# A change to a kernel

A Trainium2 kernel in raw Bass. Each change is traced through the code before it is run; then its result is given, and at the end why.

## The inputs

The reference program's inputs, by name, type and shape:

~~~text
x: float32 [16, 128, 128]
ctx_1024: float32 [16, 128, 128]
L0_xattn_Wq: float32 [128, 128]
L0_xattn_bq: float32 [128]
L0_xattn_Wk: float32 [128, 128]
L0_xattn_bk: float32 [128]
L0_xattn_Wv: float32 [128, 128]
L0_xattn_bv: float32 [128]
L0_xattn_Wo: float32 [128, 128]
L0_xattn_bo: float32 [128]
L0_ffn_Wqkv: float32 [6, 128, 3072]
L0_ffn_q_scale: float32 [6, 64]
L0_ffn_k_scale: float32 [6, 64]
L0_ffn_Wo: float32 [6, 1024, 128]
L0_ffn_ln_g: float32 [6, 128]
L0_ffn_ln_b: float32 [6, 128]
L0_ffn_W1: float32 [6, 128, 682]
L0_ffn_b1: float32 [6, 682]
L0_ffn_W2: float32 [6, 341, 128]
L0_ffn_b2: float32 [6, 128]
L1_xattn_Wq_c: float32 [128, 128]
L1_xattn_bq_c: float32 [128]
L1_xattn_Wk_s: float32 [128, 128]
L1_xattn_bk_s: float32 [128]
L1_xattn_Wv_s: float32 [128, 128]
L1_xattn_bv_s: float32 [128]
L1_xattn_Wq_s: float32 [128, 128]
L1_xattn_bq_s: float32 [128]
L1_xattn_Wk_c: float32 [128, 128]
L1_xattn_bk_c: float32 [128]
L1_xattn_Wv_c: float32 [128, 128]
L1_xattn_bv_c: float32 [128]
L1_xattn_Wg: float32 [128, 256]
L1_xattn_bg: float32 [128]
L1_ffn_wqkv: float32 [2, 128, 1536]
L1_ffn_q_scale: float32 [2, 64]
L1_ffn_k_scale: float32 [2, 64]
L1_ffn_wo: float32 [2, 512, 128]
L1_ffn_ln_g: float32 [2, 128]
L1_ffn_ln_b: float32 [2, 128]
L1_ffn_w1: float32 [2, 128, 682]
L1_ffn_b1: float32 [2, 682]
L1_ffn_w2: float32 [2, 341, 128]
L1_ffn_b2: float32 [2, 128]
~~~

## The kernel

This version passes the check below. Parts that the changes do not touch are left out, as marked.

~~~python
from contextlib import ExitStack
import numpy as np
import concourse.bass as bass
from concourse import mybir
ALU = mybir.AluOpType
ACT = mybir.ActivationFunctionType
F32 = mybir.dt.float32
I32 = mybir.dt.int32
BF16 = mybir.dt.bfloat16
AX = mybir.AxisListType
P = 128
NB = 16
TOK = NB * P
BLK = 512
NBLK = TOK // BLK
HU = 8
DH = 64
# ... lines 18 to 20 left out
EPS = 1e-5
QK_SCALE = 8.0
MAGIC = float(0x5F3759DF)
MASKED = -1e30
NSQ = 9
# ... lines 26 to 32 stand in the diff
    t = np.arange(P, dtype=np.float32)
    freqs = t[:, None] * inv_freq[None, :]
    base = (half + np.float32(0.4 * DH)) / np.float32(1.4 * DH)
# ... lines 36 to 50 left out
def build(nc, A, out):
# ... lines 52 to 59 left out
    with ExitStack() as ctx:
        sb = lambda name, shape, dt=F32: ctx.enter_context(nc.sbuf_tensor(name, shape, dt))
        sem = lambda name: ctx.enter_context(nc.semaphore(name))
        bank = [ctx.enter_context(nc.psum_tensor(f"bank{i}", [P, BLK], F32)) for i in range(8)]
        bank4 = [b[:].rearrange("p (a n) -> p a n", a=4) for b in bank]
# ... lines 65 to 91 left out
        arena = sb("arena", [P, 49 * BLK])
        raw_x, raw_c, cen, dev = (arena[:, i * TOK:(i + 1) * TOK] for i in range(4))
        slot = lambda i: arena[:, i * BLK:(i + 1) * BLK]
        quads = lambda a: a.rearrange("p (h t) -> p h t", h=4)
        x_q, x_k, x_v = (arena[:, (4 + i) * TOK:(5 + i) * TOK] for i in range(3))
        x_km = [quads(slot(28 + i)) for i in range(2)]
        x_vm = [quads(slot(30 + i)) for i in range(2)]
        x_p = [[quads(slot(32 + 2 * t + i)) for i in range(2)] for t in range(4)]
        x_pt = [quads(slot(40 + t)) for t in range(4)]
        x_rec, x_o = slot(44)[:, 0:P], slot(44)[:, P:2 * P]
        x_mx = [sb(f"x_mx{i}", [P, XH]) for i in range(2)]
        y_qk = [quads(slot(18 + i)) for i in range(2)]
        y_v, y_pt = quads(slot(20)), quads(slot(21))
        y_p = [quads(slot(22 + i)) for i in range(2)]
        y_o = [slot(30 + i) for i in range(2)]
        y_d, y_e, y_m = slot(32)[:, 0:256], slot(33)[:, 0:256], slot(34)[:, 0:256]
        g_cen = [slot(45 + i) for i in range(2)]
        g_sq = [slot(47 + i) for i in range(2)]
        half = lambda a, h: a[:, 256 * h:256 * h + 256]
        o_st = [slot(45 + k) for k in range(NBLK)]
        heads = lambda a: a.rearrange("p (h d) -> p h d", h=HU)
        hs = [[sb(f"hs{i}{j}", [P, P]) for j in range(4)] for i in range(2)]
# ... lines 114 to 126 stand in the diff
        hid = [slot(42 + c) for c in range(3)]
        fx = sb("fx", [P, 4, P])
        fx_f = fx[:].rearrange("p b t -> p (b t)")
# ... lines 130 to 150 left out
        ld_c, ld_xw, ld_yw = sem("ld_c"), sem("ld_xw"), sem("ld_yw")
        ld_x = [sem(f"ld_x{k}") for k in range(NBLK)]
        ld_qkv, ld_rot, ld_wo, ld_ff = sem("ld_qkv"), sem("ld_rot"), sem("ld_wo"), sem("ld_ff")
        c_pool = sem("c_pool")
        io_ps, io_dve, in_act = sem("io_ps"), sem("io_dve"), sem("in_act")
        out_st = sem("out_st")
        LN = {n: sem("ln_" + n) for n in "mean cen sq var bc xn".split()}
        ln_rsqrt = sem("ln_rsqrt")
        FF = {n: sem("ff_" + n) for n in "x in tok st mv rstd bc xn aff up ge gelu hid y z outer".split()}
        XP = {n: sem("xp_" + n) for n in "p act dve".split()}
        V_READY, Q_READY, K_READY, BQ_READY, BO_READY, MASKS_READY = (1, 2, 5, 7), (3, 4, 6, 8), (2, 3, 4, 5), 1, 6, 13
        YP = {n: sem("yp_" + n) for n in "w we q1 q2 qk1 qk2 v ve s sm ex sc pt pte o oe di x1 g ge gt".split()}
        X0 = {n: sem("x0_" + n) for n in "km vm s mx0 mx1 mx2 mx3 ex0 ex1 ex2 ex3 pt0 pt1 pt2 pt3 pe0 pe1 pe2 pe3 vs n y res".split()}
        UNIT = "v ve aq ak mq mk qt kt qte kte o oe y res".split()
        BANK = "mx ex ri dv pt pte".split()
        AT = {n: [sem(f"at_{n}{i}") for i in range(2)] for n in UNIT}
# ... lines 167 to 173 stand in the diff
                  dict(net=1, lo=96, hi=112, per_layer=8, layer0=6, depth=2, inner=512, pre="L1_ffn_",
                       Wqkv="wqkv", Wo="wo", W1="w1", W2="w2")]
        def layer_of(ph, p):
# ... lines 177 to 180 left out
        def nth(i, p):
            return p + 1 if i == 0 else p + 1 - PHASES[1]["lo"]
# ... lines 183 to 186 left out
        def at(eng, sem_, n):
            if n > 0:
                eng.wait_ge(sem_, n)
# ... lines 190 to 194 left out
            g, c = divmod(t - first, steps)
            f = 4 * ph["layer0"] + g
            return c, f if g < groups else -1, f - 1 if 1 <= g <= groups else -1
# ... lines 198 to 203 stand in the diff
            if k == 1:
                return nc.vector.tensor_scalar(y0.bitcast(I32), s_.bitcast(I32), -0.5, MAGIC, ALU.mult, ALU.add)
            if k in (2, 6):
# ... lines 207 to 217 left out
        def pe_mean(k, o, src):
            nc.tensor.matmul(bank[o][:], mean_w[:], src[:, k * BLK:(k + 1) * BLK], start=True, stop=True
# ... lines 220 to 231 left out
        def act_square(act, m, k):
            b = slice(k * BLK, (k + 1) * BLK)
            act.wait_ge(LN["cen"], m * 4 + (k + 1))
            nc.scalar.activation(dev[:, b], cen[:, b], ACT.Square).then_inc(LN["sq"], 1)
        def dve_centre(dve, m, k, o, src):
            b = slice(k * BLK, (k + 1) * BLK)
            dve.wait_ge(LN["mean"], m * 4 + (k + 1))
            nc.vector.tensor_tensor(cen[:, b], src[:, b], bank[o][:], ALU.subtract).then_inc(LN["cen"], 1)
        def rsqrt(dve, i, before, var_sem, T, o, b0, b1_, at_):
# ... lines 241 to 247 left out
            ins = inverse_root(i, lt_s[:, c], lt_a[:, c], lt_b[:, c], lt_y[0][:, c], lt_y[1][:, c], rstd[:, c])
            ins.then_inc(T, 1)
        def dve_normalise(dve, m, k, o, dst):
            b = slice(k * BLK, (k + 1) * BLK)
            dve.wait_ge(LN["bc"], m * 4 + (k + 1))
            nc.vector.tensor_tensor(dst[:, b], cen[:, b], bank[o][:], ALU.mult).then_inc(LN["xn"], 1)
# ... lines 254 to 278 left out
        def x_exponents(act, t, b):
            if t % 2 == 0:
                act.wait_ge(X0["mx%d" % t], b + 1)
                at(act, X0["pt%d" % t], b - 1)
                for r in range(4):
                    ins = nc.scalar.activation(x_p[t][b % 2][:, r, :], bank4[t][:, r, :], ACT.Exp,
                                               bias=x_mx[b % 2][:, 4 * t + r:4 * t + r + 1])
            else:
                act.wait_ge(X0["mx%d" % t], 2 * b + 2)
                ins = nc.scalar.activation(x_p[t][b % 2], x_p[t][b % 2], ACT.Exp)
            ins.then_inc(X0["ex%d" % t], 1)
        def x_row_max(dve, t, b):
            dve.wait_ge(X0["s"], 2 * b + (2 if t < 2 else 1))
            dst = x_mx[b % 2][:, 4 * t:4 * t + 4]
            if t % 2 == 0:
                at(dve, X0["ex%d" % t], b - 1)
                nc.vector.tensor_reduce(dst, bank4[t], AX.X, ALU.max, negate=True).then_inc(X0["mx%d" % t], 1)
            else:
                at(dve, X0["mx%d" % t], 2 * b)
                nc.vector.tensor_reduce(dst, bank4[t], AX.X, ALU.max).then_inc(X0["mx%d" % t], 1)
# ... lines 299 to 305 left out
        def _(sp):
            def load_tokens(k):
                for dst, name in ((raw_x, "x"), (raw_c, "ctx_1024")):
                    sp.dma_start(quads(group(dst, k)), A[name][4 * k:4 * k + 4].rearrange("b t d -> t b d")).then_inc(ld_x[k], 16)
# ... lines 310 to 398 left out
            def shifted_batch(ph, p):
                for i in range(1 if ph["net"] == 0 else 2):
# ... lines 401 to 408 left out
                    dst = hs[i][p % 4]
                    sp.dma_start(dst[0:DH, :], zb[0:DH, b, :]).then_inc(AT["hs"][i][p % 2], 16)
                    sp.dma_start(dst[DH:P, 1:P], zb[DH:P, b, 0:P - 1]).then_inc(AT["hs"][i][p % 2], 16)
            def shifted_group(ph, s):
# ... lines 413 to 418 left out
                if ph["net"] == 0:
                    sp.wait_ge(AT["res"][0], 4 * g + 4)
                else:
                    for i in range(2):
                        sp.wait_ge(AT["res"][i], nth(i, ph["lo"] + 2 * g + 1))
                at(sp, FF["in"] if ph["net"] == 0 else FF["tok"], f)
                b = 4 * (g % 4)
                sp.dma_start(fx[0:DH, :, :], zb[0:DH, b:b + 4, :]).then_inc(FF["x"], 16)
# ... lines 427 to 438 stand in the diff
                for s in range(lo, hi + 8):
                    if ph["net"] == 0 and lo <= s - 2 < hi:
                        turned_values(0, s - 2)
                    if s + 1 < hi:
# ... lines 443 to 446 left out
                    if ph["net"] == 0 and lo <= s - 2 < hi:
# ... lines 448 to 456 left out
            sp_phase(PHASES[0])
            next_weights(7)
            sp_phase(PHASES[1])
            sp.wait_ge(FF["tok"], 31)
            for h in range(2):
                for i in range(2):
                    sp.wait_ge(AT["res"][i], nth(i, 110 + h))
# ... lines 464 to 469 left out
            for h in range(2):
                sp.wait_ge(in_act, 2 * NBLK + h)
                sp.dma_start(out[12 + 2 * h:14 + 2 * h].rearrange("b t d -> t b d"),
                             half(o_st[3], h).rearrange("p (b d) -> p b d", b=2)).then_inc(out_st, 16)
            sp.wait_ge(out_st, 16 * (NBLK + 1))
        @block.tensor
        def _(pe):
            def turn_tokens(k):
                pe.wait_ge(ld_x[k], 48 if k == 0 else 32)
                for src, o in ((raw_x, 0), (raw_c, 1)):
# ... lines 480 to 503 left out
            def x_scores(g, b):
# ... lines 505 to 511 left out
                for t in (2 * g, 2 * g + 1):
                    rows = slice(32 * t, 32 * t + 32)
# ... lines 514 to 521 left out
            def x_values(b):
# ... lines 523 to 526 left out
                for o, w in ((0, x_vm[b % 2]), (1, v_mask)):
                    for r in range(4):
                        for t in range(4):
                            rows = slice(32 * t, 32 * t + 32)
# ... lines 531 to 538 left out
            def x_step(s):
# ... lines 540 to 544 left out
                if s == 6:
                    pe.wait_ge(X0["res"], s - 2)
                    g_mean(pe, 0, 0, 7)
                if s == 7:
                    pe.wait_ge(X0["res"], s - 2)
                    g_var(pe, 0, 0, 7)
                if s == 8:
                    pe.wait_ge(X0["res"], s - 2)
# ... lines 553 to 577 left out
            def pe_phase(ph):
                lo, hi, inner, ni = ph["lo"], ph["hi"], ph["inner"], ph["net"]
                live = lambda p: lo <= p < hi
                def project_in(i, p, part, o, name):
                    w, off = layer_of(ph, p) % 2, part * inner + (512 * i if ni == 0 else 0)
                    src = hs[i if ni else 0][p % 4]
# ... lines 584 to 601 left out
                def scores(i, p):
                    pe.wait_ge(AT["qte"][i], p + 1)
                    pe.wait_ge(AT["kte"][i], p + 1)
                    for q in range(0, P, DH):
                        for g in range(2):
                            rows = slice(DH * g, DH * g + DH)
                            nc.tensor.matmul(bank[3 + g][q:q + DH, :], ident_b[rows, rows], mask_b[1][rows, q // DH], start=True, stop=False)
                    for j in range(4):
                        for q in range(0, P, DH):
                            first, last = P * j, P * j + q + DH
                            for g in range(2):
                                rows = slice(DH * g, DH * g + DH)
                                mm = nc.tensor.matmul(bank[3 + g][q:q + DH, first:last], q_t[i][rows, P * j + q:P * j + q + DH],
                                                      k_t[i][rows, first:last], start=False, stop=j == 3)
                    mm.then_inc(AT["s"], 1)
                def scores_all(i, p):
# ... lines 618 to 620 left out
                    pe.wait_ge(AT["kte"][i], p + 1)
                    for q in range(0, P, 32):
                        for g in range(2):
                            rows = slice(DH * g, DH * g + DH)
                            own = ident_b[rows, DH * g + q % DH:DH * g + q % DH + 32]
                            nc.tensor.matmul(bank[3 + g][q:q + 32, 0:256], own, mask_b[0][rows, q // DH], start=True, stop=False)
                    pieces = [(0, 0, 32), (32, 0, 64), (64, 32, 64), (96, 64, 64)]
                    for j in range(4):
                        for q, key, n in pieces:
                            for g in range(2):
                                rows = slice(DH * g, DH * g + DH)
                                mm = nc.tensor.matmul(bank[3 + g][q:q + 32, DH * j:DH * j + n],
                                                      q_t[i][rows, P * j + q:P * j + q + 32], k_t[i][rows, P * j + key:P * j + key + n],
                                                      start=False, stop=j == 3)
                    mm.then_inc(AT["s"], 1)
                def probs_all(i, p):
                    pe.wait_ge(AG["dv"][i][0], p + 1)
                    for j in range(4):
                        mm = nc.tensor.transpose(bank4[5 + i][:, j, :], pb[i][0][p % 2][:, j * P:(j + 1) * P], ident[:])
# ... lines 640 to 654 stand in the diff
                    pe.wait_ge(AG["dv"][i][g], nth(g, p))
                    for h in range(4):
                        mm = nc.tensor.transpose(bank4[5 + g][:, h, :], pb[i][g][p % 2][:, h * P:(h + 1) * P], ident[:])
                    mm.then_inc(AG["pt"][i][g], 1)
                def values(i, p):
                    pe.wait_ge(AT["ve"][i], p + 1)
                    for g in range(2):
                        pe.wait_ge(AG["pte"][i][g], nth(g, p))
# ... lines 663 to 669 stand in the diff
                    w = layer_of(ph, p) % 2
                    if (p - lo) % ph["per_layer"] == 0:
                        pe.wait_ge(ld_wo, loaded(layer_of(ph, p) + 1, 6, 4))
                    for i in units:
                        pe.wait_ge(AT["oe"][i], p + 1)
                    n = 4 * len(units)
                    for k in range(n):
                        i, j = units[k // 4], k % 4
                        mm = nc.tensor.matmul(bank4[7][:, 0, :], wo[w][:, i, j, :] if ni == 0 else wo[w][:, j // 2, j % 2, :],
                                              o_t[i][:, j * P:(j + 1) * P], start=(k == 0), stop=(k == n - 1))
# ... lines 680 to 735 left out
                def group_norm(s, slot_):
                    n = (s + 1) // 2
                    if s % 2 == 1 and slot_ == 0:
# ... lines 739 to 741 left out
                        pe.wait_ge(X0["res"], 4 * n + 4)
# ... lines 743 to 793 left out
                def step_0(s):
# ... lines 795 to 804 left out
                        queries(0, s)
                    if s == 0:
                        x_step(NB + 1)
# ... lines 808 to 821 stand in the diff
                        if live(s - 2):
                            at(pe, AT["qte"][1], s - 1)
                        elif live(s - 3):
# ... lines 825 to 828 left out
                        at(pe, AG["ex"][0][1], s - 1)
                        scores_all(1, s - 2)
# ... lines 831 to 839 stand in the diff
                        keys(1, s)
                        at(pe, AT["sqq"], un(0, s))
                        queries(1, s)
                    if live(s - 3):
# ... lines 844 to 850 stand in the diff
                        pe.wait_ge(AT["sqk"], un(1, hi - 1))
                        for k in range(2):
                            pe.wait_ge(FF["outer"], k + 1)
                            g_mean(pe, 4 + k, k, k)
                    if s == hi + 1:
                        for k in range(2):
                            g_broadcast(pe, 4 + k, k, k)
                    if live(s - 1):
                        if live(s - 3):
                            at(pe, AT["oe"][1], s - 2)
                        elif live(s - 2):
                            at(pe, AT["kte"][1], s - 1)
                        turn(0, s - 1, 1, "mk", "kt")
                    if live(s - 2):
# ... lines 865 to 869 left out
                        if live(s - 3):
                            at(pe, AT["res"][0], s - 2)
                        else:
                            at(pe, AT["ve"][0], s - 1)
                        project_in(1, s - 2, 2, 7, "v")
                    feed_forward_0(s, 2)
                    if live(s - 1):
                        at(pe, AT["kte"][0], s)
# ... lines 878 to 882 left out
                        turn(1, s - 1, 0, "mq", "qt")
                        if live(s - 2):
# ... lines 885 to 897 stand in the diff
                            g_var(pe, 4 + k, k, k)
                def step_1(s):
# ... lines 900 to 903 left out
                    if live(s - 2):
                        if live(s - 3):
                            at(pe, AT["oe"][1], s - 2)
                        elif live(s - 4):
                            at(pe, AT["res"][1], nth(1, s - 4))
# ... lines 909 to 914 left out
                    if live(s - 1):
                        if live(s - 2):
                            at(pe, AG["pte"][0][0], nth(0, s - 2))
                        elif live(s - 3):
                            at(pe, AG["pte"][1][0], nth(0, s - 3))
                        turn(0, s - 1, 0, "mq", "qt")
                        if live(s - 2):
                            at(pe, AT["kte"][1], s - 1)
                        elif live(s - 3):
                            at(pe, AG["pte"][1][1], nth(1, s - 3))
                        turn(0, s - 1, 1, "mk", "kt")
                    feed_forward_1(s, 1)
                    if live(s - 2):
                        if live(s - 1):
                            at(pe, AT["kte"][0], s)
                        else:
                            at(pe, AT["kte"][1], s - 1)
# ... lines 932 to 994 left out
            def y_first_projections(p):
# ... lines 996 to 999 left out
                mm.then_inc(YP["q1"], 1)
# ... lines 1001 to 1006 left out
            def y_values_in(p):
                at(pe, YP["ve"], p)
                if p == 0:
                    pe.wait_ge(AT["res"][0], NLAYER * 12)
# ... lines 1011 to 1029 left out
            def y_outputs(p):
                pe.wait_ge(YP["pte"], p + 1)
                pe.wait_ge(YP["ve"], p + 1)
# ... lines 1033 to 1037 left out
            def y_gate(p):
                pe.wait_ge(YP["oe"], 2 * p + 2)
# ... lines 1040 to 1059 left out
            def half_mean(h, o):
                pe.wait_ge(FF["x"], 32 * (32 + h))
                nc.tensor.matmul(bank[o][:, 0:256], mean_w[:], half(fx_f, h), start=True, stop=True).then_inc(FF["in"], 1)
# ... lines 1063 to 1073 left out
            def half_in(h, part, c, o):
# ... lines 1075 to 1077 left out
                nc.tensor.matmul(bank[o][0:w, 0:256], w1[1][:, off:off + w], half(fxn, h), start=True, stop=True).then_inc(FF["up"], 1)
# ... lines 1079 to 1095 left out
            def tail(project_out):
                full_in(0, 1, 3)
                full_in(0, 2, 4)
                pe.wait_ge(AT["oe"][1], 112)
# ... lines 1100 to 1102 left out
                pe.wait_ge(AT["res"][0], nth(0, 111))
# ... lines 1104 to 1109 left out
                pe.wait_ge(AT["res"][1], nth(1, 111))
# ... lines 1111 to 1260 left out
        def _(act):
# ... lines 1262 to 1268 left out
            def context(k):
                act.wait_ge(io_ps, 2 * k + 2)
                nc.scalar.activation(group(ctx_t, k), bank[1 + 2 * (k % 2)][:], ACT.Copy).then_inc(in_act, 1)
            def x_values_in(k, n, o):
                act.wait_ge(XP["p"], n)
                nc.scalar.activation(group(x_v, k), bank[o][:], ACT.Copy).then_inc(XP["act"], 1)
# ... lines 1275 to 1279 left out
            def masks():
                act.wait_ge(ld_c, 80)
                nc.scalar.activation(ident_b[:], ident[:], ACT.Copy).then_inc(XP["act"], 1)
# ... lines 1283 to 1288 left out
            def x_probs(t, b):
                act.wait_ge(X0["pt%d" % t], b + 1)
                at(act, X0["vs"], b)
                nc.scalar.activation(x_pt[t], bank4[4 + t % 2], ACT.Copy).then_inc(X0["pe%d" % t], 1)
# ... lines 1293 to 1329 left out
            def gate_weights():
                act.wait_ge(ld_yw, 14 * 16)
                for g in range(2):
                    act.wait_ge(YP["w"], g + 1)
                    nc.scalar.activation(yw[:, 4 * g:4 * g + 4, :], bank4[3 + g], ACT.Copy).then_inc(YP["we"], 1)
                nc.scalar.activation(y_hb[:], yb[:, 6:7], ACT.Copy, scale=0.5).then_inc(YP["we"], 1)
            def act_phase(ph):
                lo, hi, ni = ph["lo"], ph["hi"], ph["net"]
                live = lambda p: lo <= p < hi
# ... lines 1339 to 1342 left out
                def turned(i, p, c):
                    act.wait_ge(AT["kt" if c else "qt"][i], p + 1)
                    at(act, AT["s"], un(i, p - 1))
                    nc.scalar.activation((k_t if c else q_t)[i], bank[5 + c][:], ACT.Copy
                                         ).then_inc(AT["kte" if c else "qte"][i], 1)
                def exponents(i, p, g):
                    act.wait_ge(AG["mx"][i][g], p + 1)
                    at(act, AG["pt"][i][g], nth(g, p - 2))
                    at(act, AG["ri"][i][g], nth(g, p - 2))
                    for j in range(4):
                        n = 4 * g + j
                        ins = nc.scalar.activation(pb[i][g][p % 2][:, j * P:(j + 1) * P], bank4[3 + g][:, j, :], ACT.Exp,
                                                   bias=amx[p % 2][:, i, n:n + 1],
                                                   accum_out=asum[p % 2][:, i, n:n + 1])
                    ins.then_inc(AG["ex"][i][g], 1)
                def exponents_all(i, p):
                    at(act, AG["pt"][i][0], p - 1)
                    at(act, AG["ri"][i][0], p - 1)
                    for g in range(2):
                        act.wait_ge(AG["mx"][i][g], p + 1)
                        for j in range(4):
                            h = 2 * j + g
                            ins = nc.scalar.activation(pb[i][0][p % 2][:, h * DH:(h + 1) * DH], bank[3 + g][:, j * DH:(j + 1) * DH],
                                                       ACT.Exp, bias=amx[p % 2][:, i, h:h + 1], accum_out=asum[p % 2][:, i, h:h + 1])
                        ins.then_inc(AG["ex"][i][g], 1)
                def probs_all(i, p):
                    act.wait_ge(AG["pt"][i][0], p + 1)
                    at(act, AT["o"][i], p)
                    nc.scalar.activation(pbt[i][0], bank[5 + i][:], ACT.Copy).then_inc(AG["pte"][i][0], 1)
                def probs(i, p, g):
                    act.wait_ge(AG["pt"][i][g], nth(g, p))
                    at(act, AT["o"][i], p)
# ... lines 1375 to 1394 stand in the diff
                    nc.scalar.activation(fcen, bank[2][:], ACT.Copy).then_inc(FF["tok"], 1)
                def ff_square(f):
# ... lines 1397 to 1399 left out
                def ff_affine(f):
                    if f % 4 == 0:
                        act.wait_ge(ld_ff, 192 * (f // 4 + 1))
                    if ni == 0:
# ... lines 1404 to 1407 left out
                    nc.scalar.activation(fxn, bank[2][:] if ni == 0 else fxn, ACT.Identity, scale=lnp[w][:, 0:1], bias=lnp[w][:, 1:2]
# ... lines 1409 to 1415 left out
                def step_0(s):
# ... lines 1417 to 1427 left out
                    if live(s - 1):
                        turned(0, s - 1, 0)
# ... lines 1430 to 1436 stand in the diff
                        ff_affine(f)
                    if live(s - 2):
# ... lines 1439 to 1442 left out
                    if live(s - 1) and not (c == 2 and f >= 0 and s < hi):
                        turned(0, s - 1, 1)
                    if s == hi:
                        for k in range(2):
                            g_square(act, 4 + k, k)
                    if live(s - 2):
                        if not (c == 2 and f >= 0 and s < hi):
                            probs_all(0, s - 2)
                        values(1, s - 2)
# ... lines 1452 to 1459 stand in the diff
                    c, f, before = ff_phase(ph, s)
                    if live(s - 3):
                        outputs(1, s - 3)
# ... lines 1463 to 1504 left out
            def y_project(p, a):
                act.wait_ge(YP["q1"], p + 1)
# ... lines 1507 to 1509 left out
            def y_values_in(p):
                act.wait_ge(YP["v"], p + 1)
                at(act, YP["o"], p)
                nc.scalar.activation(y_v, bank4[7], ACT.Copy).then_inc(YP["ve"], 1)
# ... lines 1514 to 1516 left out
            def y_probs(p):
                act.wait_ge(YP["pt"], p + 1)
                at(act, YP["o"], p)
                nc.scalar.activation(y_pt, bank4[4], ACT.Copy).then_inc(YP["pte"], 1)
            def y_outputs(p, a):
# ... lines 1522 to 1525 left out
                nc.scalar.activation(y_o[p % 2][:, 256 * a:256 * a + 256], bank[5][:, 256 * a:256 * a + 256], ACT.Identity,
                                     bias=yb[:, 4 + a:5 + a]).then_inc(YP["oe"], 1)
# ... lines 1528 to 1532 left out
            def output(k, o):
                act.wait_ge(io_ps, 2 * NBLK + k + 1)
                nc.scalar.activation(o_st[k], bank[o][:], ACT.Copy).then_inc(in_act, 1)
            def half_output(h, o):
                act.wait_ge(io_ps, 3 * NBLK + h)
                nc.scalar.activation(half(o_st[3], h), bank[o][:, 0:256], ACT.Copy).then_inc(in_act, 1)
            def half_square(h):
                act.wait_ge(FF["tok"], 32 + h)
                nc.scalar.activation(half(fsq, h), half(fcen, h), ACT.Square).then_inc(FF["st"], 1)
# ... lines 1542 to 1576 left out
            t1, outputs = act_phase(PHASES[1])
# ... lines 1578 to 1624 left out
        def _(pool):
# ... lines 1626 to 1631 left out
            def rotary_scales(layer):
# ... lines 1633 to 1637 left out
                for c in range(2):
                    nc.gpsimd.tensor_tensor(rot[w][:, 2 * c, :], rot_c[0 if layer < 6 else 1][:, 2 * c, :], qks[:, c, :], ALU.mult)
                    for a in range(2):
                        ins = nc.gpsimd.tensor_tensor(rot[w][:, 2 * c + 1, a * hd:(a + 1) * hd],
                                                      rot_c[0 if layer < 6 else 1][:, 2 * c + 1, a * hd:(a + 1) * hd],
                                                      qks[:, c, (1 - a) * hd:(2 - a) * hd], ALU.mult)
                ins.then_inc(rot_done, 1)
# ... lines 1645 to 1658 left out
            def pool_phase(ph):
                lo, hi, ni = ph["lo"], ph["hi"], ph["net"]
# ... lines 1661 to 1683 left out
                def divide(i, p, g):
                    pool.wait_ge(AG["ri"][i][g], nth(g, p))
# ... lines 1686 to 1731 left out
            def y_difference(p):
                pool.wait_ge(YP["oe"], 2 * p + 2)
# ... lines 1734 to 1736 left out
            def y_add(p):
                pool.wait_ge(YP["oe"], 2 * p + 1)
# ... lines 1739 to 1766 left out
        def _(dve):
# ... lines 1768 to 1788 left out
            def x_residual(b):
# ... lines 1790 to 1793 left out
                nc.vector.scalar_tensor_tensor(out=x, in0=bank4[7][:, 0, :], scalar=xbo[:, 0:1], in1=x,
                                               op0=ALU.add, op1=ALU.add).then_inc(X0["res"], 1)
# ... lines 1796 to 1826 left out
            def dve_phase(ph):
                lo, hi, ni = ph["lo"], ph["hi"], ph["net"]
                live = lambda p: lo <= p < hi
                def rotate(i, p, c):
# ... lines 1831 to 1836 left out
                    src = heads(bank[c][:])
                    nc.vector.tensor_tensor(heads(rc[i][c][p % 2]), src,
                                            r[:, 2 * c, :].unsqueeze(1).to_broadcast([P, HU, DH]), ALU.mult)
                    hd = DH // 2
                    for a in range(2):
                        dst = heads(rs[i][c])[:, :, a * hd:(a + 1) * hd]
                        ins = nc.vector.tensor_tensor(dst, src[:, :, (1 - a) * hd:(2 - a) * hd],
                                                      r[:, 2 * c + 1, a * hd:(a + 1) * hd].unsqueeze(1).to_broadcast([P, HU, hd]),
                                                      ALU.mult)
                    ins.then_inc(AT["rk" if c else "rq"], 1)
                def turned(p):
                    dve.wait_ge(AT["kt"][0], p + 1)
                    at(dve, AT["s"], un(0, p - 1))
                    nc.vector.tensor_copy(k_t[0], bank[6][:]).then_inc(AT["kte"][0], 1)
                def probs_all(p):
# ... lines 1852 to 1863 stand in the diff
                                            ).then_inc(AT["ssk" if c else "ssq"], 1)
                def newton(p, first, last):
                    for k in range(first, last):
                        if k == 0:
                            dve.wait_ge(AT["ssq"], un(1, p))
                            dve.wait_ge(AT["ssk"], un(1, p))
                            ins = nc.vector.tensor_scalar(n_s, ss[:], 1e-24, None, ALU.max)
                        else:
# ... lines 1872 to 1876 left out
                            ins = inverse_root(k, n_s, n_b, n_c, ny[0][:], ny[1][:], rnorm[p % 2][:])
                        ins.then_inc(nt, 1)
# ... lines 1879 to 1894 left out
                def row_sum(i, p, g):
                    dve.wait_ge(AG["ex"][i][g], p + 1)
                    at(dve, AG["dv"][i][g], nth(g, p - 2))
                    n = slice(4 * g, 4 * g + 4)
                    nc.vector.reciprocal(ainv[p % 2][:, i, n], asum[p % 2][:, i, n]).then_inc(AG["ri"][i][g], 1)
                def residual(i, p):
                    x = zb[:, batch_of(ph, p, i), :]
                    dve.wait_ge(AT["y"][i], nth(i, p))
                    nc.vector.tensor_tensor(x, bank4[7][:, 0, :], x, ALU.add).then_inc(AT["res"][i], 1)
                def ff_stats(f):
                    dve.wait_ge(FF["tok"], f + 1)
                    for j in range(4):
                        ins = nc.vector.bn_stats(f_st[:, j, :], ftok[:, j, :])
                    ins.then_inc(FF["st"], 1)
                def ff_aggregate(f):
                    dve.wait_ge(FF["st"], f + 1)
                    for j in range(4):
                        ins = nc.vector.bn_aggr(f_mv[:, j, :], f_st[:, j, :])
                    ins.then_inc(FF["mv"], 1)
# ... lines 1914 to 1916 left out
                def ff_newton(f):
                    for k in range(NSQ):
                        if k == 0:
                            dve.wait_ge(FF["mv"], f + 1)
                            var = f_mv[:, :, 1] if ni == 0 else bank[2][:, 0:8].rearrange("p (b a) -> p b a", a=2)[:, :, 0]
                            ins = nc.vector.tensor_scalar(f_s, var, EPS, None, ALU.add)
                        else:
                            dve.wait_ge(FF["rstd"], NSQ * f + k)
                            ins = inverse_root(k, f_s, f_b, f_c, fy[0][:], fy[1][:], fy[2][:])
                        ins.then_inc(FF["rstd"], 1)
# ... lines 1927 to 1997 left out
                def step_0(s):
                    if s == hi:
# ... lines 2000 to 2010 left out
                        sum_squares(0, s, 1)
                        sum_squares(0, s, 0)
# ... lines 2013 to 2019 stand in the diff
                    if live(s - 3):
                        residual(0, s - 3)
                    feed_forward_0(s, 1)
                    if s == hi:
                        for k in range(2):
                            g_centre(dve, 4 + k, k, k)
                    if s == hi + 1:
                        for k in range(2):
                            g_normalise(dve, 4 + k, k, k)
                    if s < hi and (s - 7) % 4 == 2 and s >= 7:
# ... lines 2030 to 2044 left out
                    if s == hi:
# ... lines 2046 to 2115 left out
            def y_gate(p, part):
                x = base_x[:, 256 * p:256 * p + 256]
                if part == 0:
# ... lines 2119 to 2121 left out
                    ins = nc.vector.scalar_tensor_tensor(out=y_m, in0=y_e, scalar=1.0, in1=y_d, op0=ALU.add, op1=ALU.mult)
                else:
                    dve.wait_ge(YP["gt"], 2 * p + 1)
                    dve.wait_ge(YP["x1"], p + 1)
                    ins = nc.vector.scalar_tensor_tensor(out=x, in0=y_m, scalar=0.5, in1=x, op0=ALU.mult, op1=ALU.add)
                ins.then_inc(YP["gt"], 1)
# ... lines 2128 to 2154 left out
            def half_centre(h, o):
                dve.wait_ge(FF["in"], 32 + h)
                nc.vector.tensor_tensor(half(fcen, h), half(fx_f, h), bank[o][:, 0:256], ALU.subtract).then_inc(FF["tok"], 1)
            def half_newton(h, o):
                c = slice(2 * h, 2 * h + 2)
                for k in range(NSQ):
                    if k == 0:
                        dve.wait_ge(FF["mv"], 32 + h)
                        var = bank[o][:, 0:4].rearrange("p (b a) -> p b a", a=2)[:, :, 0]
                        ins = nc.vector.tensor_scalar(f_s[:, c], var, EPS, None, ALU.add)
                    else:
                        dve.wait_ge(FF["rstd"], NSQ * (31 + h) + k)
                        ins = inverse_root(k, f_s[:, c], f_b[:, c], f_c[:, c], fy[0][:, c], fy[1][:, c], fy[2][:, c])
                    ins.then_inc(FF["rstd"], 1)
            def half_normalise(h, o):
                dve.wait_ge(FF["bc"], 32 + h)
                dve.wait_ge(FF["up"], 6 * 31)
                nc.vector.tensor_tensor(half(fxn, h), half(fcen, h), bank[o][:, 0:256], ALU.mult).then_inc(FF["xn"], 1)
            def half_hidden(h, c, o):
# ... lines 2174 to 2177 left out
                nc.vector.scalar_tensor_tensor(out=half(hid[c], h)[0:w, :], in0=bank[o][0:w, 0:256], scalar=b1[1][0:w, c:c + 1],
                                               in1=half(gl[c], h)[0:w, :], op0=ALU.add, op1=ALU.mult).then_inc(FF["hid"], 1)
# ... lines 2180 to 2195 left out
            def half_outer(h):
                dve.wait_ge(FF["z"], 32 + h)
                x = half(group(base_x, 3), h)
                nc.vector.tensor_tensor(x, x, half(group(z, 3), h), ALU.add).then_inc(FF["outer"], 1)
# ... lines 2200 to 2311 left out
~~~

## The check

Each version is built for the chip and then run in the instruction-level simulator with its race detector on. The run must end, and the outputs must be finite and agree with the reference within bounds. A version can fail by a data race, a semaphore race, a deadlock, NaN or inf, wrong values, a read of memory that it has not written, or a refusal by the build. The simulator fills memory that was never written with NaN and refuses most reads of bytes that still belong to an earlier tile. The race detector takes semaphore waits and drains, with what follows from them, as order. Queue order serves between TensorE's matmuls and transposes, except in the row-tile case below; on another engine it does not order a compute instruction's write after an earlier compute instruction's read, whatever the distance. It also counts as data races, when nothing orders them, two engines on one PSUM bank and 32-partition quadrant, reads included; two matmuls from different row tiles of one tiling mode into one bank and quadrant; and two Pool instructions in which different Q7 cores both read or both write the same 16 partitions, the cores being counted from each operand's start partition. A wait on an engine's compute instruction covers its earlier compute instructions. Most reads of SBUF or PSUM bytes last written under another tensor's name are refused, padding included.

## Change 1, to the kernel above

~~~diff
--- before.py
+++ after.py
@@ -26,7 +26,7 @@
 RSQ = NSQ
 P0, P1, P2 = 4.997384728560895, -3.334408639284136, 0.3755197794197683
 NLAYER = 8
-FETCH_BLOCK, SCORES_AT = 256, 60
+FETCH_BLOCK, SCORES_AT = 256, 163
 def rotary_constants(window):
     half = np.arange(0, DH, 2, dtype=np.float32)
     inv_freq = (1.0 / 10000.0 ** (half / DH)).astype(np.float32)
@@ -114,13 +114,14 @@
         rc = [[[slot(8 * i + 4 * c + j) for j in range(2)] for c in range(2)] for i in range(2)]
         rs = [[slot(8 * i + 4 * c + 2) for c in range(2)] for i in range(2)]
         sq = [[slot(8 * i + 4 * c + 3) for c in range(2)] for i in range(2)]
-        v_s = [slot(16 + i) for i in range(2)]
+        v_s = [[slot(16), slot(31)], [slot(17)] * 2]
         q_t = [slot(18 + i) for i in range(2)]
         k_t = [slot(20 + i) for i in range(2)]
         pb = [[[slot(22 + 4 * i + 2 * g + j) for j in range(2)] for g in range(2)] for i in range(2)]
         pbt = [[slot(30 + 2 * i + g) for g in range(2)] for i in range(2)]
-        vb = [slot(24 + 4 * i) for i in range(2)]
+        vb = [[slot(24), slot(25)], [slot(28)] * 2]
         o_t = [slot(34 + i) for i in range(2)]
+        o_two = arena[:, 34 * BLK:36 * BLK].rearrange("p (i n) -> p i n", i=2)
         fcen, fsq, fxn = slot(36), slot(37), slot(38)
         ftok = quads(fcen)
         gl = [slot(39 + c) for c in range(3)]
@@ -167,7 +168,7 @@
         AT["hs"] = [[sem(f"at_hs{i}{j}") for j in range(2)] for i in range(2)]
         AT.update({n: sem("at_" + n) for n in "q k rq rk sqq sqk ssq ssk s".split()})
         AG = {n: [[sem(f"at_{n}{i}{g}") for g in range(2)] for i in range(2)] for n in BANK}
-        vd = [sem(f"at_vd{i}") for i in range(2)]
+        vd = [[sem("at_vd0_even"), sem("at_vd0_odd")], [sem("at_vd1")] * 2]
         nt, rot_done = sem("nt"), sem("rot_done")
         PHASES = [dict(net=0, lo=0, hi=96, per_layer=16, layer0=0, depth=6, inner=1024, pre="L0_ffn_",
                        Wqkv="Wqkv", Wo="Wo", W1="W1", W2="W2"),
@@ -198,6 +199,10 @@
         def group_in(s):
             g, rest = divmod(s - 6, 4)
             return g if rest == 0 and 0 <= g < 24 else -1
+        def values_turned(i, p):
+            return 64 * (p // 2 + 1 if i == 0 else p + 1)
+        def value_buffer_free(eng, i, p):
+            at(eng, AT["o"][i], p - 1 if i == 0 and p < PHASES[0]["hi"] else p)
         def y_pair(t):
             return t if 0 <= t < 6 else t - 1 if 7 <= t < 9 else -1
         def inverse_root(k, s_, b_, c_, y0, y1, last):
@@ -427,12 +432,12 @@
                 sp.dma_start(fx[DH:P, :, 1:P], zb[DH:P, b:b + 4, 0:P - 1]).then_inc(FF["x"], 16)
             def turned_values(i, p):
                 sp.wait_ge(AT["ve"][i], p + 1)
-                at(sp, AT["o"][i], p)
-                v, b, c = v_s[i], vb[i][:, 0:256], vb[i][:, 256:512]
+                value_buffer_free(sp, i, p)
+                v, b, c = v_s[i][p % 2], vb[i][p % 2][:, 0:256], vb[i][p % 2][:, 256:512]
                 even, odd = slice(0, 256), slice(256, 512)
                 for dst, src in ((b[0:64, :], v[64:128, even]), (b[64:128, :], v[0:64, odd]),
                                  (c[0:64, :], v[32:96, even]), (c[64:128, :], v[32:96, odd])):
-                    sp.dma_start(dst, src).then_inc(vd[i], 16)
+                    sp.dma_start(dst, src).then_inc(vd[i][p % 2], 16)
             def sp_phase(ph):
                 lo, hi = ph["lo"], ph["hi"]
                 shifted_batch(ph, lo)
@@ -640,15 +645,15 @@
                     mm.then_inc(AG["pt"][i][0], 1)
                 def values_all(i, p):
                     pe.wait_ge(AG["pte"][i][0], p + 1)
-                    pe.wait_ge(vd[i], 64 * (p + 1))
-                    v, b, c = v_s[i], vb[i][:, 0:256], vb[i][:, 256:512]
+                    pe.wait_ge(vd[i][p % 2], values_turned(i, p))
+                    v, b, c = v_s[i][p % 2], vb[i][p % 2][:, 0:256], vb[i][p % 2][:, 256:512]
                     sources = [((0, 64), (v[:, 0:256], b)), ((64, 96), (c, c)), ((96, 128), (b, v[:, 256:512]))]
                     for j in range(2):
                         for (q0, q1), src in sources:
                             for half in range(2):
                                 for g in range(2):
                                     rows, to, h = slice(DH * g, DH * g + DH), DH * (g ^ half), j + 2 * half
-                                    mm = nc.tensor.matmul(bank4[7 - half][to:to + DH, j, q0:q1], src[g][rows, DH * h:DH * h + DH],
+                                    mm = nc.tensor.matmul(bank4[7 - half][to:to + DH, 2 * i + j, q0:q1], src[g][rows, DH * h:DH * h + DH],
                                                           pbt[i][0][rows, h * P + q0:h * P + q1], start=True, stop=True)
                     mm.then_inc(AT["o"][i], 1)
                 def probs(i, p, g):
@@ -663,7 +668,7 @@
                     for n in range(HU):
                         g, j, a = n // 4, n % 4, DH * (n % 2)
                         h = 2 * j + g
-                        mm = nc.tensor.matmul(bank4[7][a:a + DH, n // 2, :], v_s[i][:, DH * h:DH * h + DH],
+                        mm = nc.tensor.matmul(bank4[7][a:a + DH, n // 2, :], v_s[i][0][:, DH * h:DH * h + DH],
                                               pbt[i][g][:, j * P:(j + 1) * P], start=True, stop=True)
                     mm.then_inc(AT["o"][i], 1)
                 def project_out(p, units, name):
@@ -808,14 +813,15 @@
                         turn_weights()
                     if live(s - 2):
                         if live(s - 3):
-                            at(pe, AT["oe"][0], s - 2)
-                        elif live(s - 4):
-                            at(pe, AT["res"][0], s - 3)
+                            at(pe, AT["ve"][1], s - 2)
                         else:
                             pe.wait_ge(X0["res"], NB)
                         project_in(0, s - 2, 2, 7, "v")
                     if live(s - 3):
-                        at(pe, AT["oe"][0], s - 2)
+                        if live(s - 2):
+                            at(pe, AT["kte"][1], s - 1)
+                        else:
+                            at(pe, AT["oe"][1], s - 3)
                         probs_all(1, s - 3)
                     feed_forward_0(s, 0)
                     if live(s - 1):
@@ -831,9 +837,9 @@
                     if live(s - 3):
                         if live(s - 2):
                             at(pe, AT["ve"][0], s - 1)
-                        else:
-                            at(pe, AT["oe"][0], s - 2)
+                        at(pe, AT["ve"][1], s - 2)
                         at(pe, AG["pte"][1][0], s - 2)
+                        values_all(0, s - 3)
                         values_all(1, s - 3)
                     if live(s):
                         at(pe, AT["sqk"], un(0, s))
@@ -844,7 +850,7 @@
                         at(pe, AT["oe"][1], s - 2)
                         project_out(s - 3, (0, 1), 0)
                     feed_forward_0(s, 1)
-                    if live(s - 3) and live(s - 1) and s % 2:
+                    if live(s - 3) and live(s - 1):
                         pe.addr_align(FETCH_BLOCK, offset=SCORES_AT, max_nops=0)
                     if s == hi:
                         pe.wait_ge(AT["sqq"], un(1, hi - 1))
@@ -885,13 +891,6 @@
                             at(pe, AG["ex"][1][0], s - 1)
                             at(pe, AG["ex"][1][1], s - 1)
                         scores_all(0, s - 1)
-                    if live(s - 2):
-                        at(pe, AT["ve"][1], s - 1)
-                        if live(s - 1):
-                            at(pe, AT["kte"][1], s)
-                        elif live(s - 3):
-                            at(pe, AT["oe"][1], s - 2)
-                        values_all(0, s - 2)
                     feed_forward_0(s, 3)
                     if s == hi:
                         for k in range(2):
@@ -1375,20 +1374,18 @@
                     nc.scalar.activation(pbt[i][g], bank[5 + g][:], ACT.Copy).then_inc(AG["pte"][i][g], 1)
                 def values(i, p):
                     act.wait_ge(AT["v"][i], p + 1)
-                    at(act, AT["o"][i], p)
-                    nc.scalar.activation(v_s[i], bank[7][:], ACT.Copy).then_inc(AT["ve"][i], 1)
+                    value_buffer_free(act, i, p)
+                    nc.scalar.activation(v_s[i][p % 2 if ni == 0 else 0], bank[7][:], ACT.Copy).then_inc(AT["ve"][i], 1)
+                def outputs_of_both(p):
+                    act.wait_ge(AT["o"][1], p + 1)
+                    at(act, AT["y"][0], p)
+                    for half in range(2):
+                        nc.scalar.activation(o_two[:, :, 256 * half:256 * half + 256], bank[7 - half][:].rearrange("p (i n) -> p i n", i=2),
+                                             ACT.Copy).then_inc(AT["oe"][half], 1)
                 def outputs(i, p):
                     act.wait_ge(AT["o"][i], p + 1)
-                    if ni == 0:
-                        at(act, AT["y"][0], p)
-                    else:
-                        at(act, AT["y"][i], nth(i, p - 1))
-                    if ni == 0:
-                        for half in range(2):
-                            ins = nc.scalar.activation(o_t[i][:, 256 * half:256 * half + 256], bank[7 - half][:, 0:256], ACT.Copy)
-                        ins.then_inc(AT["oe"][i], 1)
-                    else:
-                        nc.scalar.activation(o_t[i], bank[7][:], ACT.Copy).then_inc(AT["oe"][i], 1)
+                    at(act, AT["y"][i], nth(i, p - 1))
+                    nc.scalar.activation(o_t[i], bank[7][:], ACT.Copy).then_inc(AT["oe"][i], 1)
                 def ff_tokens(f):
                     act.wait_ge(FF["in"], f + 1)
                     at(act, FF["bc"], f)
@@ -1430,7 +1427,7 @@
                     if c == 2 and f >= 0:
                         ff_gelu(f)
                     if live(s - 3) and not (c == 2 and f >= 0 and s < hi):
-                        outputs(1, s - 3)
+                        outputs_of_both(s - 3)
                     if s in (1, 3, 5):
                         g_square(act, (s + 1) // 2, (s + 1) // 2)
                     if c == 1 and f >= 0:
@@ -1452,8 +1449,6 @@
                     if live(s - 1):
                         turned(1, s - 1, 1)
                         turned(1, s - 1, 0)
-                    if live(s - 2):
-                        outputs(0, s - 2)
                     if 0 <= group_in(s) < 23:
                         ff_tokens(group_in(s))
                 def step_1(s):
@@ -1852,12 +1847,12 @@
                     dve.wait_ge(AG["pt"][0][0], p + 1)
                     at(dve, AT["o"][0], p)
                     nc.vector.tensor_copy(pbt[0][0], bank[5][:]).then_inc(AG["pte"][0][0], 1)
-                def outputs(p):
+                def outputs_of_both(p):
                     dve.wait_ge(AT["o"][1], p + 1)
                     at(dve, AT["y"][0], p)
-                    for part in range(2):
-                        ins = nc.vector.tensor_copy(o_t[1][:, 256 * part:256 * part + 256], bank[7 - part][:, 0:256])
-                    ins.then_inc(AT["oe"][1], 1)
+                    for half in range(2):
+                        nc.vector.tensor_copy(o_two[:, :, 256 * half:256 * half + 256], bank[7 - half][:].rearrange("p (i n) -> p i n", i=2)
+                                              ).then_inc(AT["oe"][half], 1)
                 def sum_squares(i, p, c):
                     dve.wait_ge(AT["sqk" if c else "sqq"], un(i, p))
                     nc.vector.tensor_reduce(ss[:, i, HU * c:HU * c + HU], heads(sq[i][c]), AX.X, ALU.add
@@ -2013,7 +2008,7 @@
                     if live(s - 2):
                         row_max_all(1, s - 2)
                     if s < hi and (s - 7) % 4 == 2 and s >= 7:
-                        outputs(s - 3)
+                        outputs_of_both(s - 3)
                     if live(s):
                         rotate(1, s, 1)
                         rotate(1, s, 0)
~~~

### Trace

1. Hunks in order.
- `SCORES_AT` goes from 60 to 163, an argument of `pe.addr_align`.
- `v_s[0]` becomes slots 16/31 by parity and `vb[0]` slots 24/25. `o_two` views slots 34-35, which are `o_t[0]` and `o_t[1]`.
- `vd[0]` splits into even and odd semaphores.
- New `values_turned` and `value_buffer_free` (`o[0] >= p-1` for unit 0 with p < 96).
- SP `turned_values` uses the parity buffers and the relaxed wait.
- PE `values_all` writes quarter `2*i+j` of banks 7 and 6.
- PE `values` reads `v_s[i][0]`.
- PE `step_0`: new waits before `project_in(0, s-2)` (bank 7) and `probs_all(1, s-3)` (bank 6).
- `values_all(0, s-3)` is placed directly before `values_all(1, s-3)`.
- The align is issued on every step.
- The late `values_all(0, s-2)` block goes, with `ve[1] >= s-1`, `kte[1] >= s`, `oe[1] >= s-2`.
- ACT `values` uses parity. New `outputs_of_both`: `oe[0]` now marks bank 7 read, `oe[1]` bank 6.
- ACT calls `outputs_of_both(s-3)`, and `outputs(0, s-2)` goes.
- DVE gets `outputs_of_both`, and its call is renamed.

2. Slots. `pbt[i][g] = slot(30+2i+g)`, so slot 31 is `pbt[0][1]`. `pb[i][g][j] = slot(22+4i+2g+j)`, so slots 24 and 25 are `pb[0][1][0..1]`. Does phase 0 use them? `exponents_all` and `probs_all` index only `pb[i][0]` and `pbt[i][0]`, so both are free during the phase. Earlier, slot 31 is `x_vm[1]` and slots 24-27 are `x_v`. The first write of slot 31 is ACT `values(0,1)`, behind `v[0] >= 2`. That projection follows `pe.wait_ge(X0["res"], NB)` at s=2, so the cross-attention readers are done. All are views of `arena`, so no new tensor name appears.

3. `vd` counts. Four DMAs of 16 give 64 per call. Unit 0: p=0 needs even 64, p=1 odd 64, p=2 even 128, p=95 odd 64·48 = 3072. Can p+2's increments fill p's wait? `turned_values(0,p+2)` waits `o[0] >= p+1`, which `values_all(0,p)` raises only after passing its `vd` wait. The increments are ordered behind the wait. Unit 1 keeps `64*(p+1)`.

4. Value buffers. ACT `values(0,p)` overwrites `v_s[0][p%2]`, last read for p-2 by matmuls and DMAs. `o[0] >= p-1` is exactly the completion of `values_all(0,p-2)`, which itself waited on those DMAs. In phase 1, p=96 writes slot 16 behind `o[0] >= 96`, and PE reads `v_s[i][0]`, which matches.

5. `pbt[0][0]` is single-buffered. It is written in step s for p=s-2 behind `o[0] >= s-2`, which `values_all(0,s-3)` raises in the same step. Does this form a cycle? On ACT, `probs_all(0,s-2)` stands after `outputs_of_both(s-3)`, which needs `o[1] >= s-2` from the same PE block. That block needs `pte[1][0] >= s-2`, `ve[0] >= s-1` and `vd`. Those waits stood at this position before the change. `vd[0]` for s-3 was issued in SP step s-1. No cycle shows in the printed lines. The removed block carried no wait on `pte[0][0]`, and `values_all` keeps its own `pte[i][0] >= p+1`.

6. Bank 7 in a middle step, s=10. The order is `project_in(0,8)`, ACT `values(0,8)`, `values_all(0,7)` and `(1,7)`, `outputs_of_both(7)`, `project_out(7)`, DVE `residual(0,7)`, `project_in(1,8)`, ACT `values(1,8)`.
- `project_in(0,8)` waits `ve[1] >= 8`, which is `values(1,7)`, the last reader in step 9.
- The value matmuls wait `ve[0] >= 9`.
- `project_out` waits `oe[0]` and `oe[1] >= 8`.
- `project_in(1,8)` waits `res[0] >= 8`.

Each write has its wait. At s=2 the `X0["res"]` branch holds.

7. Bank 7 in the last steps. At s=97 all the links of step 6 apply. At s=98, `live(96)` is false. The value matmuls for p=95 wait `ve[1] >= 96`, the read by `values(1,95)` in step 97, and that read follows `res[0] >= 95` through `project_in(1,95)`. The added line closes the case.

8. Bank 6. `probs_all(1,s-3)` waits `kte[1] >= s-1`, from `turned(1,s-2,1)` in step s-1. Is that the last reader in that step? The sequence there is transposes, the `pte[1][0]` read, value matmuls, the `oe[1]` read, `turn(0,·,1)` behind `oe[1] >= s-2`, the `kte[0]` read, then unit 1's key turn behind `kte[0] >= s`. So it is the last. At s=98 no turn ran in step 97, and the last reader was `outputs_of_both(94)`, giving `oe[1] = 95 = s-3`. `values_all(0,s-3)` now also writes bank 6, after `pte[1][0] >= s-2`.

9. Row tiles. Rows 0-63 and 64-127 are the two row tiles. In `values_all`, with `to = 64*(g^half)`, row tile 0 writes bank 7 partitions 0-63 and bank 6 partitions 64-127, and row tile 1 writes the complements. The map does not depend on `i`. Back-to-back calls therefore never put two row tiles into one bank and quadrant. The Trainium skill, "PSUM — Partial Sum Buffer", states that `first_mm` clears bits and not data. Every matmul here has `start=True, stop=True` on its own columns, so unit 1 (columns 256-511) leaves unit 0 (columns 0-255) intact.

10. Evacuation. `bank[7-half]` as [128,2,256] goes to `o_two[:, i, 256*half:...]`, which is `o_t[i]` at the same columns as before. The three query ranges (`q0`, `q1`) cover 0-128 for both `j`, so the whole bank is written. PSUM reads by ACT and DVE with fp32 writes to SBUF are legal. `o[1] >= p+1` covers unit 0, since matmuls complete in program order. `y[0] >= p` covers `project_out(p-1)`, which read both `o_t`.

11. `oe` counts. Each p must be evacuated once. DVE takes 7 <= s < 96 with (s-7)%4 == 2, and ACT skips when `c == 2 and f >= 0 and s < hi`. These are the unchanged conditions that shared `oe[1]`, and `oe[0]` now follows the same split. Both reach 96, consistent with `oe[1] >= 112` in `tail`. Can ACT and DVE increments be confused? Evacuation p+1 needs `o[1] >= p+2`, which comes after `project_out(p)` waited on both counts. The increments form a chain.

12. Removed waits. PE lost `kte[1] >= s` at the end of the step, and step 8 shows its equivalent at the next `probs_all(1,·)`. ACT lost `y[0] >= s-2` at the end of its step. Its neighbour `ff_tokens` has its own `FF["in"]` and `FF["bc"]` waits. The guards of the first phase-1 writes to slots 25 and 31 and to banks 6 and 7, parts of PE `step_0`, and SP lines 443-456 are left out. The Trainium skill does not say what `addr_align` accepts, and offset 163 lies inside the 256 block.

13. Weighing. Steps 2-11 found each relaxed wait matched by a second buffer and each moved PSUM write guarded, at the first, middle and last trips. The riskiest new access is `values_all(0,s-3)` into banks 7 and 6, closed by `at(pe, AT["ve"][0], s - 1)`, `at(pe, AT["ve"][1], s - 2)` and `at(pe, AG["pte"][1][0], s - 2)`. The remaining risk is an order that the dropped waits carried for omitted lines. The forecast is a pass.

Verdict before the run: it passes the check (chance of passing: 77 in 100).

### Result

The version passed the check.

## Why change 1 passed

A near version failed with a semaphore race:

~~~text
SemaphoreRace: PE (I-24176) waits for semaphore $251 at_vd0 >= 6016, which can be met by SP (I-2083) (incremented it to 5968), SP (I-2084) (incremented it to 5984), SP (I-2085) (incremented it to 6000), SP (I-2086) (incremented it to 6016) and also by SP (I-2085) (incremented it to 6000), SP (I-2086) (incremented it to 6016), SP (I-2098) (incremented it to 6032), SP (I-2099) (incremented it to 6048): on hardware the wait may pass after either.
~~~

From that version to this one:

~~~diff
--- before.py
+++ after.py
@@ -27,5 +27,5 @@
 P0, P1, P2 = 4.997384728560895, -3.334408639284136, 0.3755197794197683
 NLAYER = 8
-FETCH_BLOCK, SCORES_AT = 256, 60
+FETCH_BLOCK, SCORES_AT = 256, 163
 def rotary_constants(window):
     half = np.arange(0, DH, 2, dtype=np.float32)
@@ -169,5 +169,5 @@
         AT.update({n: sem("at_" + n) for n in "q k rq rk sqq sqk ssq ssk s".split()})
         AG = {n: [[sem(f"at_{n}{i}{g}") for g in range(2)] for i in range(2)] for n in BANK}
-        vd = [sem(f"at_vd{i}") for i in range(2)]
+        vd = [[sem("at_vd0_even"), sem("at_vd0_odd")], [sem("at_vd1")] * 2]
         nt, rot_done = sem("nt"), sem("rot_done")
         PHASES = [dict(net=0, lo=0, hi=96, per_layer=16, layer0=0, depth=6, inner=1024, pre="L0_ffn_",
@@ -200,4 +200,6 @@
             g, rest = divmod(s - 6, 4)
             return g if rest == 0 and 0 <= g < 24 else -1
+        def values_turned(i, p):
+            return 64 * (p // 2 + 1 if i == 0 else p + 1)
         def value_buffer_free(eng, i, p):
             at(eng, AT["o"][i], p - 1 if i == 0 and p < PHASES[0]["hi"] else p)
@@ -436,5 +438,5 @@
                 for dst, src in ((b[0:64, :], v[64:128, even]), (b[64:128, :], v[0:64, odd]),
                                  (c[0:64, :], v[32:96, even]), (c[64:128, :], v[32:96, odd])):
-                    sp.dma_start(dst, src).then_inc(vd[i], 16)
+                    sp.dma_start(dst, src).then_inc(vd[i][p % 2], 16)
             def sp_phase(ph):
                 lo, hi = ph["lo"], ph["hi"]
@@ -644,5 +646,5 @@
                 def values_all(i, p):
                     pe.wait_ge(AG["pte"][i][0], p + 1)
-                    pe.wait_ge(vd[i], 64 * (p + 1))
+                    pe.wait_ge(vd[i][p % 2], values_turned(i, p))
                     v, b, c = v_s[i][p % 2], vb[i][p % 2][:, 0:256], vb[i][p % 2][:, 256:512]
                     sources = [((0, 64), (v[:, 0:256], b)), ((64, 96), (c, c)), ((96, 128), (b, v[:, 256:512]))]
~~~

The fragile place is `vd[0]`. The original kernel could keep one semaphore because SP waited `at(sp, AT["o"][i], p)`, so batch p's DMAs went out only after PE had passed the wait for p-1. `value_buffer_free` relaxes this to `p - 1` for unit 0, and two batches can then be in flight.

The near version kept `vd[i]` and `64 * (p + 1)`. Its wait of 6016 = 64·94 is `values_all(0, 93)`. The increments 5968 to 6016 are likely the four DMAs of p=93, and I-2098 and I-2099 likely the first two of p=94. Batch 94 waits `ve[0] >= 95`, which follows `project_in(0, 94)`, placed before `values_all(0, 93)` in step 96, and `o[0] >= 93`, raised by `values_all(0, 92)`. Neither follows the wait of 6016 or the increments that it counts, so the increments of batch 94 can fill the count while data for p=93 is still landing. The printed lines do not show why no earlier p is reported.

The rule is stated by the Trainium skill, "DMA: Bandwidth & Descriptors", and agrees with the message. Completion is not FIFO per issuing engine, and each in-flight slot needs its own semaphore.

`then_inc(vd[i][p % 2], 16)` and `pe.wait_ge(vd[i][p % 2], values_turned(i, p))` supply that. The next user of a parity is p+2, which waits `o[0] >= p+1`, raised by `values_all(0, p)` after its `vd` wait. A chip run is not run.

The trace in hindsight. Step 3 decided it, and its counts hold (p=95 gives 64·48 = 3072). Step 13 ranked the writes to banks 7 and 6 as riskiest, while the near version failed at `vd[0]`.

Step 5, "Those waits stood at this position before the change", is false for `vd[0]`, which moved there with `values_all(0, s - 3)`. `pte[0][0] >= s-2` and `ve[1] >= s-2` are new there too.

Step 8 (unit 1's key turn) and step 10 (what raises `y[0]`) rested on left-out lines. Step 12's remark on offset 163 was a guess. Step 1, "The align is issued on every step", overstates: only `s % 2` was dropped, and `live(s - 3) and live(s - 1)` still holds. The pass settles, for the simulator, step 12's doubts on `addr_align`, the dropped waits and the phase-1 guards.

To carry over. When a change double-buffers a DMA destination and relaxes the issuer's wait by one trip, check whether the next batch's increments can reach a shared semaphore ordered neither after the consumer's wait nor after the increments which that wait counts. If they can, order them again by a wait of the issuer, or give each slot in flight its own semaphore with recounted thresholds.
